# A change to a kernel

A Trainium2 kernel in raw Bass. Each change is traced through the code before it is run; then its result is given, and at the end why.

## The inputs

From the reference program:

~~~python
kernel_name = 'mk_prb_d2_jaxref_r8_58c9eb'
~~~

The reference program's inputs, by name, type and shape:

~~~text
L0_attn_hidden_states: float32 [2, 1024, 128]
L0_attn_q_w: float32 [768, 128]
L0_attn_k_w: float32 [768, 128]
L0_attn_v_w: float32 [192, 128]
L0_attn_a_w: float32 [6, 128]
L0_attn_b_w: float32 [6, 128]
L0_attn_g_w: float32 [192, 128]
L0_attn_o_w: float32 [128, 192]
L0_attn_conv_q_w: float32 [768, 4]
L0_attn_conv_k_w: float32 [768, 4]
L0_attn_conv_v_w: float32 [192, 4]
L0_attn_A_log: float32 [6]
L0_attn_dt_bias: float32 [6]
L0_attn_norm_weight: float32 [192]
L0_ffn_Wqkv: float32 [6, 128, 3072]
L0_ffn_q_scale: float32 [6, 64]
L0_ffn_k_scale: float32 [6, 64]
L0_ffn_Wo: float32 [6, 1024, 128]
L0_ffn_ln_g: float32 [6, 128]
L0_ffn_ln_b: float32 [6, 128]
L0_ffn_W1: float32 [6, 128, 682]
L0_ffn_b1: float32 [6, 682]
L0_ffn_W2: float32 [6, 341, 128]
L0_ffn_b2: float32 [6, 128]
L1_attn_Wq: float32 [128, 128]
L1_attn_bq: float32 [128]
L1_attn_Wk: float32 [128, 128]
L1_attn_bk: float32 [128]
L1_attn_Wv: float32 [128, 128]
L1_attn_bv: float32 [128]
L1_attn_Wo: float32 [128, 128]
L1_attn_bo: float32 [128]
L1_ffn_col_emb: float32 [16, 128]
L1_ffn_gate_w1: float32 [128, 64]
L1_ffn_gate_b1: float32 [64]
L1_ffn_gate_w2: float32 [64, 16]
L1_ffn_gate_b2: float32 [16]
L1_ffn_W_cols: float32 [16, 128, 32]
L1_ffn_b_cols: float32 [16, 32]
L1_ffn_proj_w: float32 [512, 128]
L1_ffn_proj_b: float32 [128]
L1_ffn_ln_g: float32 [128]
L1_ffn_ln_b: float32 [128]
~~~

## The kernel

This version passes the check below. Parts that the changes do not touch are left out, as marked.

~~~python
# ... lines 1 to 4 stand in the diff
F32 = mybir.dt.float32
BF16 = mybir.dt.bfloat16
I32 = mybir.dt.int32
ALU = mybir.AluOpType
ACT = mybir.ActivationFunctionType
AX = mybir.AxisListType.X
P = 128
BATCH, SEQ, D = 2, 1024, 128
NT = BATCH * SEQ // P
TB = SEQ // P
NEG = -1e30
EXP_MAX = 87.0
def buffers(nc, ctx):
    taken = []
    def sb(name, shape, dt=F32):
        return ctx.enter_context(nc.sbuf_tensor(name, shape, dt))
    def ps(name, shape, dt=F32):
        return ctx.enter_context(nc.psum_tensor(name, shape, dt))
    def sem(name):
        taken.append(nc.alloc_semaphore(name))
        return taken[-1]
    def clear():
        if taken:
            nc.clear_and_free_semaphores(taken)
            nc.all_engine_barrier()
    ctx.callback(clear)
    return sb, ps, sem
RSQRT_STEPS = 15
def rsqrt(eng, y, x, tmp, low, shift, done, n, tick):
    def step(ins, k):
        ins.then_inc(done, 1)
        eng.wait_ge(done, n + k)
        eng.sem_inc(tick, 1)
    step(eng.tensor_scalar(x, x, shift, low, ALU.add, ALU.max), 1)
    step(eng.tensor_scalar(y.bitcast(I32), x.bitcast(I32), -0.5, float(0x5F3759DF), ALU.mult, ALU.add), 2)
    step(eng.tensor_scalar(x, x, -0.5, None, ALU.mult), 3)
    for i in range(3):
        step(eng.tensor_tensor(tmp, y, y, ALU.mult), 4 * i + 4)
        step(eng.tensor_tensor(tmp, tmp, x, ALU.mult), 4 * i + 5)
        step(eng.tensor_scalar(tmp, tmp, 1.5, None, ALU.add), 4 * i + 6)
        last = eng.tensor_tensor(y, tmp, y, ALU.mult)
# ... lines 46 to 52 stand in the diff
        st = sb(tag + "_st", [P, NT, 6])
        mv = sb(tag + "_mv", [P, NT, 2])
# ... lines 55 to 63 stand in the diff
                dve.bn_stats(st[:, t, :], x[:, t, :]).then_inc(st_rdy, 1)
            dve.wait_ge(st_rdy, NT)
# ... lines 66 to 88 stand in the diff
                    mm = pe.transpose(tp[g % 2][:, k, :], xn[:, GT * g + k, :], ident[:])
                mm.then_inc(tp_done, 1)
        @block.scalar
        def _(act):
            for g in range(NT // GT):
# ... lines 94 to 100 stand in the diff
        vT = sb("vT", [P, len(VB), BATCH * SEQ])
        gate = sb("gate", [P, NT, VD])
        beta = sb("beta", [P, NT, GH])
        logdecay = sb("logdecay", [P, NT, GH])
        decay = sb("decay", [P, 3, NT, GH])
        rinv = sb("rinv", [P, 2 * GH, NT])
# ... lines 107 to 120 stand in the diff
KD, VD = GH * HK, GH * HV
VB = [(0, 128), (128, VD - 128)]
NBLK = 2 * GH + len(VB)
LEVELS = 7
FIRST, LAST = 4, LEVELS - 1
BLK = 1 << FIRST
PROBS = GH * P // BLK
# ... lines 128 to 143 stand in the diff
        zab = sb("d_zab", [P, NT, 2 * GH])
        za = sb("d_za", [P, NT, GH])
# ... lines 146 to 151 left out
        unit = sb("d_unit", [P, 4 * GH - 1])
        proj = [ps(f"d_proj{i}", [P, SEQ]) for i in range(2)]
# ... lines 154 to 160 stand in the diff
        raw_rdy = sem("d_raw_rdy")
        conv_rdy = sem("d_conv_rdy")
# ... lines 163 to 176 left out
        tick = {e: sem(f"d_tick_{e}") for e in ("pe", "act", "dve", "pool")}
        def rows(f):
            return P if f < 2 * GH else VB[f - 2 * GH][1]
        def convolved(f, b):
            if f < GH:
                return qT[:, f, bass.ds(b * SEQ, SEQ)]
            if f < 2 * GH:
# ... lines 184 to 195 stand in the diff
            pe.wait_ge(init, 1)
            with pe.Fori(0, BATCH) as b:
                for f in range(NBLK):
                    i = b * NBLK + f
                    m = rows(f)
                    pe.wait_ge(conv_rdy, i + 1)
                    pe.sem_inc(tick["pe"], 1)
# ... lines 203 to 207 left out
                    if f >= 2:
# ... lines 209 to 213 left out
                        for c in range(SEQ // 512):
                            mm = pe.matmul(norms[c][0:2 * GH, :], unit[:, 2 * GH - 1 - head:4 * GH - 1 - head],
                                           sqd[f % 2][:, 512 * c:512 * c + 512], start=(head == 0), stop=(head == 2 * GH - 1),
                                           skip_group_check=True)
# ... lines 218 to 335 left out
        def _(pool):
            pool.wait_ge(ssq_rdy, 1)
            flat = rinv[:].rearrange("p f t -> p (f t)")
            rsqrt(pool, flat, ssq[:], rs_tmp[:], 0.0, 1e-6, rinv_step, 0, tick["pool"])
            pool.wait_ge(rinv_step, RSQRT_STEPS)
            pool.tensor_scalar(rinv[:, 0:GH, :], rinv[:, 0:GH, :], float(HK) ** -0.5, None, ALU.mult).then_inc(rinv_rdy, 1)
            pool.wait_ge(rinv_rdy, 1)
def delta_chunks(nc, spare, ident, identb, kqT, vT, gate, beta, logdecay, rinv, decay, dram):
    with ExitStack() as ctx:
        sb, ps, sem = buffers(nc, ctx)
        tri = sb("c_tri", [P, 3, P])
# ... lines 347 to 376 left out
        t_ps = [ps(f"c_tps{a}", [P, 512]) for a in range(2)]
        g_ps = ps("c_gps", [P, 512])
        s_ps = ps("c_sps", [P, 512])
# ... lines 380 to 390 left out
        block = ctx.enter_context(nc.Block())
# ... lines 392 to 400 left out
        def heads(bank, n=P, k=HALF, at=0):
# ... lines 402 to 423 left out
        def _(sp):
            sp.dma_start(tri[:], dram["d_tri"]).then_inc(const_ld, 16)
            sp.dma_start(causal[:], dram["d_causal"]).then_inc(const_ld, 16)
            sp.dma_start(blocks[:], dram["d_blocks"][:, FIRST:LAST, :]).then_inc(const_ld, 16)
            sp.dma_start(eye[:], dram["ident"][0:BLK, 0:BLK].rearrange("(o i) c -> o i c", o=1).broadcast_to([PROBS, BLK, BLK]))\
              .then_inc(const_ld, 16)
            sp.wait_ge(cleared, 1)
            for i in range(2):
                sp.dma_start(rows_of(first_in[i]), inv[0][:]).then_inc(xo_done, 16)
            sp.wait_ge(xo_done, 32)
            for m in range(UNITS):
                sp.wait_ge(amt_rdy, PAIRS * m + PAIRS)
                if m >= 2:
                    sp.wait_ge(bm_ld, 16 * (m - 1))
                sp.dma_start(rows_of(lower_out[m % 2]), amt[m % 3][:, :, 0, :]).then_inc(ao_done, 16)
                sp.wait_ge(ao_done, 16 * (m + 1))
                if m >= 1:
                    sp.wait_ge(bx_rdy, m)
                sp.dma_start(bm[:], diagonal_of(lower_out[m % 2])).then_inc(bm_ld, 16)
                sp.wait_ge(bx_rdy, m + 1)
                if m >= 2:
                    sp.wait_ge(inv_ld, 16 * (m - 1))
                sp.dma_start(diagonal_of(first_in[m % 2]), bx[:]).then_inc(xo_done, 16)
                sp.wait_ge(xo_done, 32 + 16 * (m + 1))
                if m >= 2:
                    sp.wait_ge(u_done, at_level(m - 2, LAST, 1))
                    sp.wait_ge(tt_done, at_turn(m - 2, LAST - 1, 1))
                sp.dma_start(inv[m % 2][:], rows_of(first_in[m % 2])).then_inc(inv_ld, 16)
# ... lines 452 to 734 left out
        def _(pool):
# ... lines 736 to 781 left out
            gates = gate[:].rearrange("p t (h v) -> p t h v", h=GH)
            pool.tensor_tensor(gates, gates, r_q, ALU.mult).then_inc(scaled, 1)
            pool.wait_ge(small_rdy, 4)
            pool.wait_ge(scaled, 1)
            for s in range(-2, UNITS + 1):
# ... lines 787 to 796 left out
                        level(s + 1, l)
# ... lines 798 to 869 stand in the diff
    causal = np.where(t < r, np.float32(NEG), np.float32(0))
    blocks = np.stack([(r // (2 * n) == t // (2 * n)) & (t % (2 * n) >= n) & (r % (2 * n) < n)
                       for n in (1 << l for l in range(LEVELS))], 1).astype(np.float32)
    return np.ascontiguousarray(tri), causal, np.ascontiguousarray(blocks)
def pack_delta_weights(q_w, k_w, v_w, a_w, b_w, g_w, o_w, conv_q_w, conv_k_w, conv_v_w):
    w_qkv = np.ascontiguousarray(np.concatenate([q_w, k_w, v_w], 0).T)
    w_abg = np.ascontiguousarray(np.concatenate([a_w, b_w, g_w], 0).T)
    conv = np.zeros((NBLK * P, KCONV), np.float32)
    conv[0:2 * KD + VD] = np.concatenate([conv_q_w, conv_k_w, conv_v_w], 0)
    wo = np.zeros((len(VB) * P, D), np.float32)
# ... lines 880 to 882 left out
DEPTH, HEADS, DH, WIN = 6, 16, 64, 32
INNER = HEADS * DH
DFF = int(D * 4 * 2 / 3)
HP = HEADS // 2
NWIN = P // WIN
FB = [(0, 128), (128, 128), (256, DFF - 256)]
# ... lines 889 to 895 left out
WPARTS = [(0, 1300), (1300, 2600), (2600, 3900), (3900, NWC)]
TILES = DEPTH * NT
GT = 4
# ... lines 899 to 908 left out
def local_layers(nc, x, h0, ident, identb, dram):
    with ExitStack() as ctx:
        sb, ps, sem = buffers(nc, ctx)
# ... lines 912 to 916 left out
        sq = sb("l_sq", [P, 2, 512])
# ... lines 918 to 923 left out
        qT = [sb(f"l_qT{i}", [P, HP, P]) for i in range(2)]
        kT = sb("l_kT", [P, HP, WIN + 2 * P])
# ... lines 926 to 933 left out
        oT = sb("l_oT", [P, HP, P])
        xt = sb("l_xt", [P, GT, D])
        st = sb("l_st", [P, GT, 6])
        mv = sb("l_mv", [P, GT, 2])
        shift = sb("l_shift", [P, GT])
        xn = sb("l_xn", [P, GT, D])
        xnT = sb("l_xnT", [P, 512])
# ... lines 941 to 944 left out
        A = [ps(f"l_A{i}", [P, 512]) for i in range(2)]
        S = ps("l_S", [P, HEADS, 2 * WIN])
        T = [ps(f"l_T{i}", [P, 512]) for i in range(2)]
        O = [ps(f"l_O{i}", [P, 512]) for i in range(2)]
        const_ld = sem("l_const_ld")
        w_ld = [sem(f"l_w_ld{i}") for i in range(2)]
# ... lines 951 to 957 left out
        s_done, mx_rdy, sd_rdy, e_rdy, rs_sum, rs_rdy, p_rdy = (sem("l_" + s) for s in (
            "s_done", "mx_rdy", "sd_rdy", "e_rdy", "rs_sum", "rs_rdy", "p_rdy"))
        v_done, v_rdy, vw_rdy = (sem("l_" + s) for s in ("v_done", "v_rdy", "vw_rdy"))
        pT_done, pT_rdy, pv_done, oS_rdy, oT_done, oT_rdy, y_done, h_rdy = (sem("l_" + s) for s in (
            "pT_done", "pT_rdy", "pv_done", "oS_rdy", "oT_done", "oT_rdy", "y_done", "h_rdy"))
        x_done, x_rdy, st_rdy, mv_rdy, var_rdy, xn_rdy, xnT_done, xnT_rdy = (sem("l_" + s) for s in (
            "x_done", "x_rdy", "st_rdy", "mv_rdy", "var_rdy", "xn_rdy", "xnT_done", "xnT_rdy"))
        g_done, gl_rdy, a_done, u_rdy, f_done, f_rdy, edge_rdy, side_rdy = (sem("l_" + s) for s in (
            "g_done", "gl_rdy", "a_done", "u_rdy", "f_done", "f_rdy", "edge_rdy", "side_rdy"))
        shift_rdy = sem("l_shift_rdy")
        back_done, back_rdy = sem("l_back_done"), sem("l_back_rdy")
        block = ctx.enter_context(nc.Block())
# ... lines 970 to 977 left out
        def w_need(layer):
            return 16 * len(WPARTS) * (layer // 2 + 1)
# ... lines 980 to 982 left out
        def _(sp):
            def weights(layer, part):
                c0, c1 = WPARTS[part]
                sp.dma_start(wts[layer % 2][:, c0:c1], dram["l_wts"][layer, :, c0:c1]).then_inc(w_ld[layer % 2], 16)
            def tables(layer):
                sp.dma_start(tab[layer % 2][:], dram["l_tables"]).then_inc(tab_ld[layer % 2], 16)
                sp.dma_start(scales[layer % 2][:].rearrange("p a d -> p (a d)"),
                             dram["l_scales"][layer:layer + 1].broadcast_to([P, 4 * DH])).then_inc(tab_ld[layer % 2], 16)
            def spread_values(m):
# ... lines 992 to 997 left out
                for e in range(2):
                    r = DH * e
                    if m % TB:
# ... lines 1001 to 1003 left out
                    if e == 0:
# ... lines 1005 to 1016 stand in the diff
            for n in range(FIRST_SLOT, LAST_SLOT + 1):
# ... lines 1018 to 1027 left out
        def _(pe):
            def project(m, j):
                i = 4 * m + j
                if j == 0:
                    if m % NT == 0:
                        pe.wait_ge(w_ld[(m // NT) % 2], w_need(m // NT))
                    if m >= NT:
                        k = m // GT - 4
                        pe.wait_ge(f_rdy, k + 1)
                        if k % 2 == 1:
                            pe.wait_ge(side_rdy, k // 2 + 1)
                if i >= 2:
                    pe.wait_ge(sq_rdy, i - 1)
                    pe.wait_ge(rope_rdy, i - 1)
                pe.matmul(A[j % 2][:], cols(m), w_of(m)[:, C_QKV + 512 * j:C_QKV + 512 * j + 512],
                          start=True, stop=True).then_inc(pq_done, 1)
# ... lines 1044 to 1249 left out
        def _(act):
# ... lines 1251 to 1297 left out
            def keep_x(k):
                act.wait_ge(x_done, k + 1)
                act.wait_ge(xn_rdy, k)
                act.activation(xt[:].rearrange("p a d -> p (a d)"), O[0][:], ACT.Copy).then_inc(x_rdy, 1)
            def keep_norm(k):
# ... lines 1303 to 1305 left out
                act.activation(xnT[:], O[0][:], ACT.Identity, scale=w[:, C_LN:C_LN + 1], bias=w[:, C_LN + 1:C_LN + 2]).then_inc(xnT_rdy, 1)
            def normed(n, k):
                act.wait_ge(shift_rdy, k + 1)
                act.wait_ge(xnT_done, k)
                for i in range(GT):
                    c = 2 * HEADS + i
                    last = act.activation(xn[:, i, :], xt[:, i, :], ACT.Identity, scale=rn[n % 2][:, c:c + 1], bias=shift[:, i:i + 1])
                last.then_inc(xn_rdy, 1)
            def gelu(k, i):
                cn = FB[i][1]
                act.wait_ge(g_done, 3 * k + i + 1)
                act.wait_ge(u_rdy, 3 * k)
# ... lines 1318 to 1325 stand in the diff
                act.activation(H[0:DH, b, c:c + 512], banks[g][0:DH, :], ACT.Copy).then_inc(h0_rdy, 1)
            for n in range(FIRST_SLOT, LAST_SLOT + 1):
                if group_at(n, 3) is not None:
                    gelu(group_at(n, 3), 2)
                if has(n + 2):
# ... lines 1331 to 1337 stand in the diff
                    keep_pT(n - 1, 1)
                    keep_pT(n - 1, 0)
# ... lines 1340 to 1599 left out
def local_layer_constants():
# ... lines 1601 to 1606 left out
    scale = np.concatenate([base[None, :] ** power[:, None]] * 2, -1).astype(np.float32)
# ... lines 1608 to 1613 left out
    first = (np.arange(2)[None, :, None] == 1) & (np.arange(P)[:, None, None] < WIN) & (j < WIN)
# ... lines 1615 to 1623 left out
    for f, (c0, cn) in enumerate(FB):
# ... lines 1625 to 1631 left out
AH, AD = 16, D // 16
SPAN = 3 * P
# ... lines 1634 to 1640 stand in the diff
        wo = sb("a_wo", [P, D])
        bias = sb("a_bias", [P, 2 * QUADS])
        bias_q = sb("a_bias_q", [P, QUADS])
        row_b = sb("a_row_b", [P, 2, D])
        mask = sb("a_mask", [P, SPAN])
        qT = sb("a_qT", [P, QUADS, NT * P])
        kT = sb("a_kT", [P, QUADS, NT * P])
# ... lines 1648 to 1651 left out
        oS = sb("a_oS", [P, 512])
# ... lines 1653 to 1662 stand in the diff
            "pv_done oS_rdy ot_done inv_rdy on_rdy onT_done onT_rdy y_done x_rdy").split())
        NC = NT * P // 512
        loads = ((w[:], "a_w"), (wo[:], "a_wo"), (bias[:], "a_bias"), (mask[:], "a_mask"))
# ... lines 1666 to 1671 stand in the diff
        def near(t):
            return -1 if t % TB else 0, 1 if t % TB < TB - 1 else 0
# ... lines 1674 to 1676 left out
        def around(t):
            lo, hi = near(t)
# ... lines 1679 to 1687 stand in the diff
                j, g = h // GROUP, h % GROUP
                r, (c0, c1) = slice(VW * g, VW * g + VW), cols(t)
                n = AH * t + h
                if n >= GROUP:
                    pe.wait_ge(mx_rdy, n - GROUP + 1)
# ... lines 1693 to 1789 left out
            def weights(t, h):
                c0, c1 = cols(t)
                if t >= RING:
                    past = t - RING
                    act.wait_ge(pv_done, 2 * (past + near(past)[1]) + (1 if h < AH // 2 else 2))
                act.wait_ge(t_done, AH * t + h + 1)
                act.activation(pT[t % RING][:, h, c0:c1], t_ps[h % 2][:, c0:c1], ACT.Exp).then_inc(p_rdy, 1)
# ... lines 1797 to 1872 left out
        def _(pool):
            pool.memset(v[:], 1.0).then_inc(init, 1)
            pool.wait_ge(w_ld, LOADED)
            pool.tensor_tensor(x[:], x[:], row_b[:, 1:2, :].to_broadcast([P, NT, D]), ALU.add).then_inc(bo_rdy, 1)
            def clear(t, j):
                lo, hi = near(t)
                heads = slice(GROUP * j, GROUP * j + GROUP)
                pool.wait_ge(p_rdy, AH * t + GROUP * j + GROUP)
                if lo == -1:
                    part = pT[t % RING][:, heads, 0:P]
                    last = pool.affine_select(out=part, in_=part, pattern=[[0, GROUP], [1, P]], compare_op=ALU.is_ge, fill=0.0,
                                              base=0, channel_multiplier=-1)
                if hi == 1:
                    part = pT[t % RING][:, heads, 2 * P:3 * P]
                    last = pool.affine_select(out=part, in_=part, pattern=[[0, GROUP], [-1, P]], compare_op=ALU.is_ge, fill=0.0,
                                              base=0, channel_multiplier=1)
                last.then_inc(sel_rdy, 1)
            for t in range(NT):
                for j in range(QUADS):
                    clear(t, j)
def pack_attention_weights(Wq, Wk, Wv, Wo, bq, bk):
    def spread(m):
# ... lines 1895 to 1905 left out
NCOL, NNEU = 16, 32
# ... lines 1907 to 1924 stand in the diff
        xsq = sb("m_xsq", [P, NT, D])
        xss, xrs, xtm = (sb("m_" + n, [P, NT]) for n in ("xss", "xrs", "xtm"))
        hT = sb("m_hT", [GATE_H + 1, NT * P])
        cT = sb("m_cT", [P, CB, NT * P])
        sg, lg, ex, ca = (sb("m_" + n, [P, NT, NCOL]) for n in ("sg", "lg", "ex", "ca"))
# ... lines 1930 to 1934 left out
        mv = sb("m_mv", [P, NT, 2])
        var, rstd, rtm, shift, magic = (sb("m_" + n, [P, NT]) for n in ("var", "rstd", "rtm", "shift", "magic"))
        gp = [ps(f"m_gp{i}", [P, 512]) for i in range(4)]
# ... lines 1938 to 1947 stand in the diff
        NGELU = NG * (1 + CB)
# ... lines 1949 to 1957 stand in the diff
        def row(i, n):
# ... lines 1959 to 1968 stand in the diff
                  .then_inc(stored, 16)
            sp.wait_ge(stored, 16 * NG)
        @block.tensor
        def _(pe):
            def project(n, lhs, m, g):
                if n >= 4:
                    pe.wait_ge(g_rdy, n - 3)
                pe.matmul(gp[n % 4][0:m, :], lhs, xnT[:, 512 * g:512 * g + 512], start=True, stop=True).then_inc(g_done, 1)
# ... lines 1977 to 1986 left out
            def mix(g):
                pe.wait_ge(comb_rdy, CB * (g + 1))
                if g >= 2:
                    pe.wait_ge(y_rdy, g - 1)
                for k in range(4):
                    t = 4 * g + k
                    for c in range(CB):
# ... lines 1994 to 2007 stand in the diff
            mm.then_inc(gat_done, 1)
            pe.wait_ge(embT_rdy, 1)
            for t in range(NT):
                mm = pe.matmul(sim[:, t, :], xnT[:, P * t:P * t + P], embT[:], start=True, stop=True, skip_group_check=True)
            mm.then_inc(sim_done, 1)
            for g in range(1, NG):
                columns(g)
            pe.wait_ge(g_rdy, NGELU)
            pe.wait_ge(step, MIX_STEPS)
            for g in range(NG):
# ... lines 2018 to 2024 stand in the diff
                if g + 1 < NG:
                    spread_out(g + 1)
# ... lines 2027 to 2037 stand in the diff
                act.activation(cT[:, c, 512 * g:512 * g + 512], gp[n % 4][:], ACT.Gelu, bias=bcol[:, c:c + 1]).then_inc(g_rdy, 1)
            for g in range(NG):
                act.wait_ge(g_done, g + 1)
                act.activation(hT[0:GATE_H, 512 * g:512 * g + 512], gp[g][0:GATE_H, :], ACT.Gelu, bias=bcol[0:GATE_H, CB:CB + 1])\
                   .then_inc(g_rdy, 1)
            for c in range(CB):
                column(NG + c)
            act.wait_ge(embT_done, 1)
            act.activation(embT[:], yp[0][:, 0:NCOL], ACT.Copy).then_inc(embT_rdy, 1)
# ... lines 2047 to 2049 left out
            act.activation(sg[:], sg[:], ACT.Exp, scale=-1.0).then_inc(act_step, 1)
# ... lines 2051 to 2054 left out
            for g in range(NG):
                act.wait_ge(wT_done, g + 1)
                act.activation(wT[:, 512 * g:512 * g + 512], gp[g][:], ACT.Copy).then_inc(wT_rdy, 1)
            for a, (g0, g1) in enumerate(PARTS):
                act.wait_ge(shift_rdy, a + 1)
                for t in range(4 * g0, 4 * g1):
                    act.activation(y[:, t, :], y[:, t, :], ACT.Identity, bias=shift[:, t:t + 1], scale=rstd[:, t:t + 1]).then_inc(z_rdy, 1)
        @block.vector
        def _(dve):
            dve.tensor_tensor(xsq[:], xn[:], xn[:], ALU.mult).then_inc(xss_rdy, 1)
# ... lines 2065 to 2071 stand in the diff
            dve.wait_ge(xss_rdy, 1)
            dve.tensor_reduce(xss[:], xsq[:], AX, ALU.add).then_inc(xss_rdy, 1)
            dve.wait_ge(ers_step, RSQRT_STEPS)
            dve.tensor_scalar(emb[:], emb[:], ers[:], None, ALU.mult).then_inc(ers_step, 1)
# ... lines 2076 to 2081 left out
            dve.wait_ge(gat_done, 1)
            link(dve.tensor_scalar(sg[:], gat[:], -EXP_MAX, None, ALU.max))
            dve.wait_ge(sim_done, 1)
            dve.wait_ge(xrs_step, RSQRT_STEPS)
# ... lines 2086 to 2156 left out
        def _(pool):
            pool.wait_ge(ess_rdy, 1)
            rsqrt(pool, ers[:], ess[:], etm[:], 1e-24, 0.0, ers_step, 0, ptick)
# ... lines 2160 to 2166 stand in the diff
def pack_mixture_weights(W_cols, b_cols, gate_b1, gate_w2, gate_b2, proj_w, proj_b, ln_g, ln_b):
    w = np.ascontiguousarray(W_cols.transpose(1, 0, 2).reshape(D, NCOL * NNEU))
    pw = np.ascontiguousarray(proj_w.reshape(CB, P, D).transpose(1, 0, 2))
    bcol = np.zeros((P, CB + 1), np.float32)
    bcol[:, 0:CB] = b_cols.reshape(CB, P).T
    bcol[0:GATE_H, CB] = gate_b1
    return w, pw, bcol, np.concatenate([gate_w2, gate_b2[None]]), np.concatenate([proj_b, ln_g, ln_b])[None]
def mixture_constants():
    block, col = np.arange(P)[:, None] // STRIP, np.arange(P)[:, None] % STRIP
    spread = (NCOL // CB * block + np.arange(P)[None, :] // NNEU == col).astype(np.float32)
    return spread, np.arange(NCOL, 0, -1, dtype=np.float32)[None]
def program(nc, dram):
    with ExitStack() as ctx:
        sb, ps, sem = buffers(nc, ctx)
        x = sb("x", [P, NT, D])
        xn = sb("xn", [P, NT, D])
# ... lines 2183 to 2202 stand in the diff
           L0_ffn_b2, L1_attn_Wq, L1_attn_bq, L1_attn_Wk, L1_attn_bk, L1_attn_Wv, L1_attn_bv, L1_attn_Wo, L1_attn_bo,
           L1_ffn_col_emb, L1_ffn_gate_w1, L1_ffn_gate_b1, L1_ffn_gate_w2, L1_ffn_gate_b2, L1_ffn_W_cols, L1_ffn_b_cols,
           L1_ffn_proj_w, L1_ffn_proj_b, L1_ffn_ln_g, L1_ffn_ln_b):
    import concourse.bacc as bacc
    from concourse.bass_utils import run_bass_kernel_spmd
    import ml_dtypes
    A = np.ascontiguousarray
    bf16 = ml_dtypes.bfloat16
    w_qkv, w_abg, w_conv, wo = pack_delta_weights(*[A(a) for a in (
        L0_attn_q_w, L0_attn_k_w, L0_attn_v_w, L0_attn_a_w, L0_attn_b_w, L0_attn_g_w, L0_attn_o_w,
        L0_attn_conv_q_w, L0_attn_conv_k_w, L0_attn_conv_v_w)])
    tri, causal, blocks = delta_constants()
# ... lines 2215 to 2220 left out
    m_w, m_pw, m_bcol, m_gw2, m_rows = pack_mixture_weights(*[A(a) for a in (
        L1_ffn_W_cols, L1_ffn_b_cols, L1_ffn_gate_b1, L1_ffn_gate_w2, L1_ffn_gate_b2, L1_ffn_proj_w, L1_ffn_proj_b, L1_ffn_ln_g, L1_ffn_ln_b)])
    m_spread, m_order = mixture_constants()
# ... lines 2224 to 2233 left out
    dram = {k: nc.dram_tensor("in_" + k, a.shape, mybir.dt.from_np(a.dtype), kind="ExternalInput").ap() for k, a in arrays.items()}
# ... lines 2235 to 2238 left out
~~~

## The check

Each version is built for the chip and then run in the instruction-level simulator with its race detector on. The run must end, and the outputs must be finite and agree with the reference within bounds. A version can fail by a data race, a semaphore race, a deadlock, NaN or inf, wrong values, a read of memory that it has not written, or a refusal by the build. The simulator fills memory that was never written with NaN and refuses most reads of bytes that still belong to an earlier tile.

## Change 1, to the kernel above

~~~diff
--- before.py
+++ after.py
@@ -1,4 +1,5 @@
 from contextlib import ExitStack
+from dataclasses import dataclass
 import numpy as np
 import concourse.bass as bass
 from concourse import mybir
@@ -46,7 +47,7 @@
         if i < 2:
             step(last, 4 * i + 7)
     last.then_inc(done, 1)
-def normalise(nc, x, xn, xnT, ident, tag):
+def normalise(nc, x, xn, xnT, ident, tag, begin_loads):
     GT = 4
     with ExitStack() as ctx:
         sb, ps, sem = buffers(nc, ctx)
@@ -55,9 +56,12 @@
         rstd = sb(tag + "_rstd", [P, NT])
         tmp = sb(tag + "_tmp", [P, NT])
         tp = [ps(f"{tag}_tp{i}", [P, GT, P]) for i in range(2)]
-        st_rdy, mv_rdy, rs_rdy, centred, xn_rdy, tp_done, xnT_rdy, tick = (sem(f"{tag}_{s}") for s in (
-            "st_rdy", "mv_rdy", "rs_rdy", "centred", "xn_rdy", "tp_done", "xnT_rdy", "tick"))
+        st_rdy, mv_rdy, rs_rdy, xn_rdy, tp_done, xnT_rdy, tick = (sem(f"{tag}_{s}") for s in (
+            "st_rdy", "mv_rdy", "rs_rdy", "xn_rdy", "tp_done", "xnT_rdy", "tick"))
         block = ctx.enter_context(nc.Block())
+        @block.sync
+        def _(sp):
+            begin_loads(sp)
         @block.vector
         def _(dve):
             for t in range(NT):
@@ -66,23 +70,14 @@
             for t in range(NT):
                 dve.bn_aggr(mv[:, t, :], st[:, t, :]).then_inc(mv_rdy, 1)
             dve.wait_ge(mv_rdy, NT)
-            for g in range(NT // GT):
-                s = slice(GT * g, GT * g + GT)
-                dve.tensor_tensor(xn[:, s, :], x[:, s, :], mv[:, s, 0:1].to_broadcast([P, GT, D]), ALU.subtract).then_inc(centred, 1)
+            rsqrt(dve, rstd[:], mv[:, :, 1], tmp[:], 0.0, 1e-5, rs_rdy, 0, tick)
             dve.wait_ge(rs_rdy, RSQRT_STEPS)
-            for g in range(NT // GT):
-                s = slice(GT * g, GT * g + GT)
-                dve.wait_ge(centred, g + 1)
-                dve.tensor_tensor(xn[:, s, :], xn[:, s, :],
-                                  rstd[:, s].rearrange("p (t o) -> p t o", o=1).to_broadcast([P, GT, D]), ALU.mult).then_inc(xn_rdy, 1)
-        @block.gpsimd
-        def _(pool):
-            pool.wait_ge(mv_rdy, NT)
-            rsqrt(pool, rstd[:], mv[:, :, 1], tmp[:], 0.0, 1e-5, rs_rdy, 0, tick)
+            for t in range(NT):
+                dve.tensor_scalar(xn[:, t, :], x[:, t, :], mv[:, t, 0:1], rstd[:, t:t + 1], ALU.subtract, ALU.mult).then_inc(xn_rdy, 1)
         @block.tensor
         def _(pe):
             for g in range(NT // GT):
-                pe.wait_ge(xn_rdy, g + 1)
+                pe.wait_ge(xn_rdy, GT * g + GT)
                 if g >= 2:
                     pe.wait_ge(xnT_rdy, g - 1)
                 for k in range(GT):
@@ -94,7 +89,7 @@
                 act.wait_ge(tp_done, g + 1)
                 act.activation(xnT(GT * g, GT), tp[g % 2][:].rearrange("p t q -> p (t q)"), ACT.Copy).then_inc(xnT_rdy, 1)
             act.wait_ge(xnT_rdy, NT // GT)
-def gated_delta(nc, x, xn, ident, identb, dram):
+def gated_delta(nc, x, xn, ident, identb, dram, load_inputs):
     with ExitStack() as ctx:
         sb, ps, sem = buffers(nc, ctx)
         kqT = sb("kqT", [P, 2, GH, BATCH * SEQ])
@@ -107,14 +102,32 @@
         cleared = sem("cleared")
         with ExitStack() as first:
             xnT = first.enter_context(nc.sbuf_tensor("xnT", [P, BATCH, KCONV - 1 + SEQ], F32))
+            wsb, _, wsem = buffers(nc, first)
+            w_qkv = wsb("d_w_qkv", [P, 2 * KD + VD])
+            w_abg = wsb("d_w_abg", [P, 2 * GH + VD])
+            w_conv = wsb("d_w_conv", [P, NBLK, KCONV])
+            dt_bias = wsb("d_dt_bias", [P, GH])
+            a_log = wsb("d_a_log", [P, GH])
+            tri = wsb("d_tri", [P, 3, P])
+            w_ld = wsem("d_w_ld")
+            def load_weights(sp):
+                for dst, src in ((w_qkv[:], dram["d_w_qkv"]), (w_abg[:], dram["d_w_abg"]), (w_conv[:], dram["d_w_conv"]),
+                                 (dt_bias[:], dram["d_dt_bias"].broadcast_to([P, GH])),
+                                 (a_log[:], dram["d_a_log"].broadcast_to([P, GH])), (tri[:], dram["d_tri"])):
+                    sp.dma_start(dst, src).then_inc(w_ld, 16)
             with nc.Block() as block:
-                @block.vector
-                def _(dve):
-                    dve.memset(xnT[:, :, 0:KCONV - 1], 0.0)
-                    dve.memset(vT[:], 0.0).then_inc(cleared, 1)
-                    dve.wait_ge(cleared, 1)
-            normalise(nc, x, xn, lambda t, n: xnT[:, t // TB, KCONV - 1 + P * (t % TB):KCONV - 1 + P * (t % TB + n)], ident, "n0")
-            delta_inputs(nc, ident, xnT, kqT[:, 1], kqT[:, 0], vT, gate, (beta, logdecay), rinv, decay, dram)
+                @block.sync
+                def _(sp):
+                    load_inputs(sp)
+                @block.gpsimd
+                def _(pool):
+                    pool.memset(xnT[:, :, 0:KCONV - 1], 0.0)
+                    pool.memset(vT[:], 0.0).then_inc(cleared, 1)
+                    pool.wait_ge(cleared, 1)
+            normalise(nc, x, xn, lambda t, n: xnT[:, t // TB, KCONV - 1 + P * (t % TB):KCONV - 1 + P * (t % TB + n)], ident, "n0",
+                      load_weights)
+            delta_inputs(nc, ident, xnT, kqT[:, 1], kqT[:, 0], vT, gate, (beta, logdecay), rinv, decay,
+                         (w_qkv, w_abg, w_conv, dt_bias, a_log, tri, w_ld))
         delta_chunks(nc, x[:].rearrange("p t d -> p (t d)"), ident, identb, kqT, vT, gate, beta, logdecay, rinv, decay, dram)
         delta_outputs(nc, x, ident, gate, dram)
 GH, HK, HV, KCONV = 6, 128, 32, 4
@@ -128,16 +141,11 @@
 SMALL = NT * GH
 SERIES = range(15, 1, -2)
 GATE_G = 13 + len(SERIES)
-def delta_inputs(nc, ident, xnT, qT, kT, vT, gate, beta, rinv, decay, dram):
+def delta_inputs(nc, ident, xnT, qT, kT, vT, gate, beta, rinv, decay, weights):
     beta, logdecay = beta
     with ExitStack() as ctx:
         sb, ps, sem = buffers(nc, ctx)
-        w_qkv = sb("d_w_qkv", [P, 2 * KD + VD])
-        w_abg = sb("d_w_abg", [P, 2 * GH + VD])
-        w_conv = sb("d_w_conv", [P, NBLK, KCONV])
-        dt_bias = sb("d_dt_bias", [P, GH])
-        a_log = sb("d_a_log", [P, GH])
-        tri = sb("d_tri", [P, 3, P])
+        w_qkv, w_abg, w_conv, dt_bias, a_log, tri, w_ld = weights
         conv = [sb(f"d_conv{i}", [P, SEQ]) for i in range(2)]
         sqd = [sb(f"d_sqd{i}", [P, SEQ]) for i in range(2)]
         rs_tmp = sb("d_rs_tmp", [P, 2 * GH * NT])
@@ -154,7 +162,6 @@
         norms = [ps(f"d_norms{i}", [P, 512]) for i in range(2)]
         zp = [ps(f"d_zp{i}", [P, 512]) for i in range(2)]
         sums = norms[1]
-        w_ld = sem("d_w_ld")
         init = sem("d_init")
         unit_rdy = sem("d_unit_rdy")
         proj_done = sem("d_proj_done")
@@ -184,12 +191,6 @@
                 return kT[:, f - GH, bass.ds(b * SEQ, SEQ)]
             return vT[0:rows(f), f - 2 * GH, bass.ds(b * SEQ, SEQ)]
         block = ctx.enter_context(nc.Block())
-        @block.sync
-        def _(sp):
-            for dst, src in ((w_qkv[:], dram["d_w_qkv"]), (w_abg[:], dram["d_w_abg"]), (w_conv[:], dram["d_w_conv"]),
-                             (dt_bias[:], dram["d_dt_bias"].broadcast_to([P, GH])),
-                             (a_log[:], dram["d_a_log"].broadcast_to([P, GH])), (tri[:], dram["d_tri"])):
-                sp.dma_start(dst, src).then_inc(w_ld, 16)
         @block.tensor
         def _(pe):
             pe.wait_ge(w_ld, 96)
@@ -798,72 +799,81 @@
                 if has(s - 1):
                     gated(s - 1)
 def delta_outputs(nc, x, ident, og, dram):
+    PAIR, QUAD = 2, 4
     with ExitStack() as ctx:
         sb, ps, sem = buffers(nc, ctx)
-        nw = sb("o_nw", [P, VD])
+        nw = sb("o_nw", [P, len(VB)])
         wo = sb("o_wo", [P, len(VB), D])
         sq = [sb(f"o_sq{i}", [P, VD]) for i in range(2)]
         ms = sb("o_ms", [P, NT])
         rstd = sb("o_rstd", [P, NT])
         tmp = sb("o_tmp", [P, NT])
-        on = [sb(f"o_on{i}", [P, VD]) for i in range(2)]
-        oT = [sb(f"o_oT{i}", [P, len(VB), P]) for i in range(2)]
-        tp = [ps(f"o_tp{i}", [P, 512]) for i in range(2)]
-        yp = [ps(f"o_yp{i}", [P, 512]) for i in range(2)]
-        x_ld, w_ld, ms_rdy, rs_rdy, on_rdy, tp_done, oT_rdy, y_done, x_rdy, tick = (sem("o_" + s) for s in (
-            "x_ld", "w_ld", "ms_rdy", "rs_rdy", "on_rdy", "tp_done", "oT_rdy", "y_done", "x_rdy", "tick"))
+        oT = [sb(f"o_oT{i}", [P, PAIR, len(VB), P]) for i in range(3)]
+        tp = [ps(f"o_tp{i}", [P, PAIR, len(VB), P]) for i in range(3)]
+        yp = [ps(f"o_yp{i}", [P, QUAD, D]) for i in range(NT // QUAD)]
+        x_ld, w_ld, wo_rdy, ms_rdy, rs_rdy, tp_done, oT_rdy, y_done, x_rdy, tick = (sem("o_" + s) for s in (
+            "x_ld", "w_ld", "wo_rdy", "ms_rdy", "rs_rdy", "tp_done", "oT_rdy", "y_done", "x_rdy", "tick"))
         block = ctx.enter_context(nc.Block())
         @block.sync
         def _(sp):
-            sp.dma_start(nw[:], dram["d_nw"].broadcast_to([P, VD])).then_inc(w_ld, 16)
             sp.dma_start(wo[:], dram["d_wo"]).then_inc(w_ld, 16)
-        @block.scalar
-        def _(act):
-            act.dma_start(x[:], dram["x"].rearrange("(t p) d -> p t d", p=P)).then_inc(x_ld, 16)
+            for c, (c0, cn) in enumerate(VB):
+                sp.dma_start(nw[0:cn, c:c + 1], dram["d_nw"][:, c0:c0 + cn].rearrange("o d -> d o")).then_inc(w_ld, 16)
+            sp.dma_start(x[:], dram["x"].rearrange("(t p) d -> p t d", p=P)).then_inc(x_ld, 16)
+        @block.vector
+        def _(dve):
             for t in range(NT):
                 if t >= 2:
-                    act.wait_ge(ms_rdy, t - 1)
-                act.activation(sq[t % 2][:], og[:, t, :], ACT.Square, scale=float(VD) ** -0.5, accum_out=ms[:, t:t + 1]).then_inc(ms_rdy, 1)
-            for t in range(NT):
-                act.wait_ge(tp_done, t + 1)
-                for c, (c0, cn) in enumerate(VB):
-                    last = act.activation(oT[t % 2][0:cn, c, :], tp[t % 2][0:cn, P * c:P * c + P], ACT.Copy)
-                last.then_inc(oT_rdy, 1)
-        @block.gpsimd
-        def _(pool):
-            pool.wait_ge(ms_rdy, NT)
-            rsqrt(pool, rstd[:], ms[:], tmp[:], 0.0, 1e-5, rs_rdy, 0, tick)
-        @block.vector
-        def _(dve):
-            dve.wait_ge(w_ld, 32)
+                    dve.wait_ge(ms_rdy, t - 1)
+                dve.tensor_tensor_reduce(sq[t % 2][:], og[:, t, :], og[:, t, :], 1.0 / VD, 0.0, ALU.mult, ALU.add,
+                                         accum_out=ms[:, t:t + 1]).then_inc(ms_rdy, 1)
             dve.wait_ge(rs_rdy, RSQRT_STEPS)
             dve.wait_ge(x_ld, 16)
             for t in range(NT):
-                if t >= 2:
-                    dve.wait_ge(tp_done, t - 1)
-                dve.scalar_tensor_tensor(on[t % 2][:], og[:, t, :], rstd[:, t:t + 1], nw[:], ALU.mult, ALU.mult).then_inc(on_rdy, 1)
-                if t >= 1:
-                    dve.wait_ge(y_done, t)
-                    dve.tensor_tensor(x[:, t - 1, :], x[:, t - 1, :], yp[(t - 1) % 2][:, 0:D], ALU.add).then_inc(x_rdy, 1)
-            dve.wait_ge(y_done, NT)
-            dve.tensor_tensor(x[:, NT - 1, :], x[:, NT - 1, :], yp[(NT - 1) % 2][:, 0:D], ALU.add).then_inc(x_rdy, 1)
+                dve.wait_ge(y_done, t + 1)
+                dve.scalar_tensor_tensor(x[:, t, :], yp[t // QUAD][:, t % QUAD, :], rstd[:, t:t + 1], x[:, t, :], ALU.mult, ALU.add)\
+                   .then_inc(x_rdy, 1)
             dve.wait_ge(x_rdy, NT)
+        @block.gpsimd
+        def _(pool):
+            pool.wait_ge(w_ld, 16 * (1 + len(VB)))
+            for c, (c0, cn) in enumerate(VB):
+                pool.tensor_scalar(wo[0:cn, c, :], wo[0:cn, c, :], nw[0:cn, c:c + 1], None, ALU.mult).then_inc(wo_rdy, 1)
+            pool.wait_ge(ms_rdy, NT)
+            rsqrt(pool, rstd[:], ms[:], tmp[:], 0.0, 1e-5, rs_rdy, 0, tick)
+        @block.scalar
+        def _(act):
+            for u in range(NT // PAIR):
+                act.wait_ge(tp_done, u + 1)
+                if u >= 3:
+                    act.wait_ge(y_done, PAIR * (u - 2))
+                for c, (c0, cn) in enumerate(VB):
+                    last = act.activation(oT[u % 3][0:cn, :, c, :], tp[u % 3][0:cn, :, c, :], ACT.Copy)
+                last.then_inc(oT_rdy, 1)
         @block.tensor
         def _(pe):
-            pe.wait_ge(w_ld, 32)
-            for t in range(NT):
-                pe.wait_ge(on_rdy, t + 1)
-                if t >= 2:
-                    pe.wait_ge(oT_rdy, t - 1)
-                for c, (c0, cn) in enumerate(VB):
-                    mm = pe.transpose(tp[t % 2][0:cn, P * c:P * c + P], on[t % 2][:, c0:c0 + cn], ident[:])
+            def turn(u):
+                if u >= 3:
+                    pe.wait_ge(oT_rdy, u - 2)
+                for k in range(PAIR):
+                    for c, (c0, cn) in enumerate(VB):
+                        mm = pe.transpose(tp[u % 3][0:cn, k, c, :], og[:, PAIR * u + k, c0:c0 + cn], ident[:])
                 mm.then_inc(tp_done, 1)
-                pe.wait_ge(oT_rdy, t + 1)
-                if t >= 2:
-                    pe.wait_ge(x_rdy, t - 1)
-                for c, (c0, cn) in enumerate(VB):
-                    mm = pe.matmul(yp[t % 2][:, 0:D], oT[t % 2][0:cn, c, :], wo[0:cn, c, :], start=(c == 0), stop=(c == 1))
-                mm.then_inc(y_done, 1)
+            def project(u):
+                pe.wait_ge(oT_rdy, u + 1)
+                for k in range(PAIR):
+                    t = PAIR * u + k
+                    for c, (c0, cn) in enumerate(VB):
+                        mm = pe.matmul(yp[t // QUAD][:, t % QUAD, :], oT[u % 3][0:cn, k, c, :], wo[0:cn, c, :], start=(c == 0),
+                                       stop=(c == 1), skip_group_check=True)
+                    mm.then_inc(y_done, 1)
+            turn(0)
+            turn(1)
+            pe.wait_ge(wo_rdy, len(VB))
+            for u in range(NT // PAIR):
+                if u + 2 < NT // PAIR:
+                    turn(u + 2)
+                project(u)
 def delta_constants():
     r, t = np.arange(P)[:, None], np.arange(P)[None, :]
     tri = np.stack([r <= t, r > t, np.ones((P, P), bool)], 1).astype(np.float32)
@@ -1005,12 +1015,10 @@
                         sp.dma_start(vw[p][r:r + DH, 3, :], vn[p][DH:P, e, :]).then_inc(vw_rdy, 16)
                     else:
                         sp.dma_start(vw[p][r:r + DH, 1, :], vn[p][0:DH, e, :]).then_inc(vw_rdy, 16)
-            weights(0, 0)
+            for part in range(4):
+                weights(0, part)
             tables(0)
-            weights(0, 1)
             sp.dma_start(maskb[:], dram["l_mask"]).then_inc(const_ld, 16)
-            for part in (2, 3):
-                weights(0, part)
             tables(1)
             for part in range(4):
                 weights(1, part)
@@ -1318,8 +1326,6 @@
                 act.activation(gl[0:cn, i, :], O[i % 2][0:cn, :], ACT.Gelu,
                                bias=wts[(k // 4) % 2][0:cn, C_B1 + i:C_B1 + i + 1]).then_inc(gl_rdy, 1)
             banks = (T[0], T[1], O[0], O[1])
-            act.wait_ge(w_ld[0], w_need(0))
-            act.wait_ge(w_ld[1], w_need(1))
             for g in range(4):
                 b, c = group_cols(g)
                 act.wait_ge(h0_done, g + 1)
@@ -1331,7 +1337,7 @@
                     square(n + 2, 1)
                 if group_at(n, 2) is not None:
                     k = group_at(n, 2)
-                    if k % 4 == 0 and k >= 8:
+                    if k % 4 == 0:
                         act.wait_ge(w_ld[(k // 4) % 2], w_need(k // 4))
                     keep_norm(k)
                 if has(n - 1):
@@ -1634,7 +1640,7 @@
 QUADS, GROUP = 4, 4
 VW, VS = 32, 16
 RING = 3
-def windowed_attention(nc, x, xnT, ident, dram):
+def windowed_attention(nc, x, xn, xnT, ident, dram, load_mixture):
     with ExitStack() as ctx:
         sb, ps, sem = buffers(nc, ctx)
         w = sb("a_w", [P, 2 * QUADS + 1, D])
@@ -1653,10 +1659,6 @@
         inv = sb("a_inv", [P, AH])
         on = sb("a_on", [P, D])
         onT = sb("a_onT", [P, P])
-        s_ps = [ps(f"a_s{i}", [P, 512]) for i in range(GROUP)]
-        t_ps = [ps(f"a_t{i}", [P, 512]) for i in range(2)]
-        m_ps = ps("a_m", [P, 512])
-        o_ps = ps("a_o", [P, 512])
         (w_ld, init, bo_rdy, bq_rdy, proj_done, q_rdy, k_rdy, v_done, v_rdy, s_done, mx_rdy, nm_done, qa_rdy, t_done, p_rdy, sel_rdy,
          pv_done, oS_rdy, ot_done, inv_rdy, on_rdy, onT_done, onT_rdy, y_done, x_rdy) = (sem("a_" + s) for s in (
             "w_ld init bo_rdy bq_rdy proj_done q_rdy k_rdy v_done v_rdy s_done mx_rdy nm_done qa_rdy t_done p_rdy sel_rdy "
@@ -1666,6 +1668,15 @@
         LOADED = 16 * (len(loads) + 1)
         TURNED, VALUED = 2, 4
         STEPS = NT + VALUED
+        def load_weights(sp):
+            for dst, name in loads:
+                sp.dma_start(dst, dram[name]).then_inc(w_ld, 16)
+            sp.dma_start(row_b[:].rearrange("p a d -> p (a d)"), dram["a_row_b"].broadcast_to([P, 2 * D])).then_inc(w_ld, 16)
+        normalise(nc, x, xn, lambda t, n: xnT[:, P * t:P * (t + n)], ident, "n1", load_weights)
+        s_ps = [ps(f"a_s{i}", [P, 512]) for i in range(GROUP)]
+        t_ps = [ps(f"a_t{i}", [P, 512]) for i in range(2)]
+        m_ps = ps("a_m", [P, 512])
+        o_ps = ps("a_o", [P, 512])
         block = ctx.enter_context(nc.Block())
         def has(t):
             return 0 <= t < NT
@@ -1679,9 +1690,7 @@
             return slice(P * (t + lo), P * (t + hi + 1))
         @block.sync
         def _(sp):
-            for dst, name in loads:
-                sp.dma_start(dst, dram[name]).then_inc(w_ld, 16)
-            sp.dma_start(row_b[:].rearrange("p a d -> p (a d)"), dram["a_row_b"].broadcast_to([P, 2 * D])).then_inc(w_ld, 16)
+            load_mixture(sp)
         @block.tensor
         def _(pe):
             def scores(t, h):
@@ -1907,18 +1916,44 @@
 GATE_H = D // 2
 CB = NCOL * NNEU // P
 STRIP = P // CB
-def column_mixture(nc, x, xn, xnT, ident, dram):
+@dataclass
+class Mixture:
+    w: object
+    pw: object
+    gw1: object
+    gw2: object
+    bcol: object
+    rows: object
+    emb: object
+    spread: object
+    order: object
+    loaded: object
+    load: object
+def mixture_weights(nc, ctx, dram):
+    sb, ps, sem = buffers(nc, ctx)
+    w = sb("m_w", [P, CB * P])
+    pw = sb("m_pw", [P, CB, D])
+    gw1 = sb("m_gw1", [P, GATE_H])
+    gw2 = sb("m_gw2", [GATE_H + 1, NCOL])
+    bcol = sb("m_bcol", [P, CB + 1])
+    rows = sb("m_rows", [P, 3, D])
+    emb = sb("m_emb", [NCOL, D])
+    spread = sb("m_spread", [P, P])
+    order = sb("m_order", [P, NCOL])
+    loaded = sem("m_loaded")
+    def load(sp):
+        for dst, name in ((gw1[:], "m_gw1"), (w[:], "m_w"), (bcol[:], "m_bcol"), (emb[:], "m_emb"), (gw2[:], "m_gw2"),
+                          (pw[:], "m_pw"), (spread[:], "m_spread")):
+            sp.dma_start(dst, dram[name]).then_inc(loaded, 16)
+        sp.dma_start(order[:], dram["m_order"].broadcast_to([P, NCOL])).then_inc(loaded, 16)
+        sp.dma_start(rows[:].rearrange("p a d -> p (a d)"), dram["m_rows"].broadcast_to([P, 3 * D])).then_inc(loaded, 16)
+    return Mixture(w, pw, gw1, gw2, bcol, rows, emb, spread, order, loaded, load)
+def column_mixture(nc, x, xn, xnT, ident, dram, mixture):
     with ExitStack() as ctx:
         sb, ps, sem = buffers(nc, ctx)
-        w = sb("m_w", [P, CB * P])
-        pw = sb("m_pw", [P, CB, D])
-        gw1 = sb("m_gw1", [P, GATE_H])
-        gw2 = sb("m_gw2", [GATE_H + 1, NCOL])
-        bcol = sb("m_bcol", [P, CB + 1])
-        rows = sb("m_rows", [P, 3, D])
-        emb = sb("m_emb", [NCOL, D])
-        spread = sb("m_spread", [P, P])
-        order = sb("m_order", [P, NCOL])
+        w, pw, gw1, gw2, bcol = mixture.w, mixture.pw, mixture.gw1, mixture.gw2, mixture.bcol
+        rows, emb, spread, order, loaded = mixture.rows, mixture.emb, mixture.spread, mixture.order, mixture.loaded
+        LOADED = 16 * 9
         embT = sb("m_embT", [P, NCOL])
         esq = sb("m_esq", [NCOL, D])
         ess, ers, etm = (sb("m_" + n, [NCOL, 1]) for n in ("ess", "ers", "etm"))
@@ -1938,10 +1973,10 @@
         sim = ps("m_sim", [P, NT, NCOL])
         gat = ps("m_gat", [P, NT, NCOL])
         yp = [ps(f"m_yp{i}", [P, 512]) for i in range(2)]
-        (first_ld, gate_ld, late_ld, emb_step, ess_rdy, ers_step, embT_done, embT_rdy, xss_rdy, xrs_step, g_done, g_rdy, sim_done, gat_done,
+        (emb_step, ess_rdy, ers_step, embT_done, embT_rdy, xss_rdy, xrs_step, g_done, g_rdy, sim_done, gat_done,
          step, act_step, wT_done, wT_rdy, sp_done, comb_rdy, y_done, biased, y_rdy, st_rdy, mv_rdy, rs_step, shift_rdy, z_rdy, out_step,
          out_rdy, stored, init, ptick) = (sem("m_" + s) for s in (
-            "first_ld gate_ld late_ld emb_step ess_rdy ers_step embT_done embT_rdy xss_rdy xrs_step g_done g_rdy sim_done gat_done "
+            "emb_step ess_rdy ers_step embT_done embT_rdy xss_rdy xrs_step g_done g_rdy sim_done gat_done "
             "step act_step wT_done wT_rdy sp_done comb_rdy y_done biased y_rdy st_rdy mv_rdy rs_step shift_rdy z_rdy out_step "
             "out_rdy stored init ptick").split())
         NG = NT * P // 512
@@ -1949,9 +1984,6 @@
         MIX_EX, MIX_STEPS = 7, 15
         ROOTS = 11
         PARTS = ((0, 3), (3, 4))
-        first = ((gw1[:], "m_gw1"), (w[:], "m_w"), (bcol[:], "m_bcol"))
-        gates = ((emb[:], "m_emb"), (gw2[:], "m_gw2"))
-        late = ((pw[:], "m_pw"), (spread[:], "m_spread"))
         block = ctx.enter_context(nc.Block())
         def over(small, n):
             return small.rearrange("p (t o) -> p t o", o=1).to_broadcast([P, small.shape[1], n])
@@ -1959,10 +1991,6 @@
             return rows[:, i:i + 1, :].to_broadcast([P, n, D])
         @block.sync
         def _(sp):
-            for dst, name in first:
-                sp.dma_start(dst, dram[name]).then_inc(first_ld, 16)
-            for dst, name in late:
-                sp.dma_start(dst, dram[name]).then_inc(late_ld, 16)
             for g in range(NG):
                 sp.wait_ge(out_rdy, g + 1)
                 sp.dma_start(dram["out"].rearrange("(t p) d -> p t d", p=P)[:, 4 * g:4 * g + 4, :], x[:, 4 * g:4 * g + 4, :])\
@@ -1994,14 +2022,13 @@
                         mm = pe.matmul(yp[g % 2][:, D * k:D * k + D], cT[:, c, P * t:P * t + P], pw[:, c, :], start=(c == 0),
                                        stop=(c == CB - 1), skip_group_check=True)
                 mm.then_inc(y_done, 1)
-            pe.wait_ge(first_ld, 16 * len(first))
+            pe.wait_ge(loaded, LOADED)
             for g in range(NG):
                 project(g, gw1[:], GATE_H, g)
             columns(0)
             pe.wait_ge(ers_step, RSQRT_STEPS + 1)
             pe.transpose(yp[0][:, 0:NCOL], emb[:], ident[0:NCOL, 0:NCOL]).then_inc(embT_done, 1)
             pe.wait_ge(g_rdy, NG)
-            pe.wait_ge(gate_ld, 16 * (len(gates) + 2))
             pe.wait_ge(init, 1)
             for t in range(NT):
                 mm = pe.matmul(gat[:, t, :], hT[:, P * t:P * t + P], gw2[:], start=True, stop=True, skip_group_check=True)
@@ -2018,7 +2045,6 @@
                 for k in range(4):
                     mm = pe.transpose(gp[g][:, P * k:P * k + P], strips[:, 4 * g + k, :, :].rearrange("p a b -> p (a b)"), ident[:])
                 mm.then_inc(wT_done, 1)
-            pe.wait_ge(late_ld, 16 * len(late))
             pe.wait_ge(wT_rdy, NG)
             spread_out(0)
             for g in range(NG):
@@ -2027,11 +2053,7 @@
                 mix(g)
         @block.scalar
         def _(act):
-            for dst, name in gates:
-                act.dma_start(dst, dram[name]).then_inc(gate_ld, 16)
-            act.dma_start(order[:], dram["m_order"].broadcast_to([P, NCOL])).then_inc(gate_ld, 16)
-            act.dma_start(rows[:].rearrange("p a d -> p (a d)"), dram["m_rows"].broadcast_to([P, 3 * D])).then_inc(gate_ld, 16)
-            act.wait_ge(first_ld, 16 * len(first))
+            act.wait_ge(loaded, LOADED)
             def column(n):
                 g, c = (n - NG) // CB, (n - NG) % CB
                 act.wait_ge(g_done, n + 1)
@@ -2065,7 +2087,7 @@
             dve.memset(hT[GATE_H:GATE_H + 1, :], 1.0)
             dve.memset(strips[:], 0.0)
             dve.memset(magic[:], float(0x5F3759DF - (1 << 30) - (1 << 22))).then_inc(init, 1)
-            dve.wait_ge(gate_ld, 16 * (len(gates) + 2))
+            dve.wait_ge(loaded, LOADED)
             dve.tensor_tensor(esq[:], emb[:], emb[:], ALU.mult).then_inc(emb_step, 1)
             dve.wait_ge(emb_step, 1)
             dve.tensor_reduce(ess[:], esq[:], AX, ALU.add).then_inc(ess_rdy, 1)
@@ -2160,7 +2182,7 @@
             pool.wait_ge(ers_step, RSQRT_STEPS)
             pool.wait_ge(xss_rdy, 2)
             rsqrt(pool, xrs[:], xss[:], xtm[:], 1e-24, 0.0, xrs_step, 0, ptick)
-            pool.wait_ge(gate_ld, 16 * (len(gates) + 2))
+            pool.wait_ge(loaded, LOADED)
             pool.wait_ge(xrs_step, RSQRT_STEPS)
             pool.tensor_tensor(xn[:], xn[:], row(0, NT), ALU.add).then_inc(biased, 1)
             pool.tensor_tensor(x[:], x[:], row(2, NT), ALU.add).then_inc(biased, 1)
@@ -2183,20 +2205,18 @@
         ident = sb("ident", [P, P])
         identb = sb("identb", [P, P], BF16)
         loaded = sem("loaded")
-        with nc.Block() as block:
-            @block.sync
-            def _(sp):
-                for dst, src in ((x[:], dram["x"].rearrange("(t p) d -> p t d", p=P)), (ident[:], dram["ident"]),
-                                 (identb[:], dram["identb"])):
-                    sp.dma_start(dst, src).then_inc(loaded, 16)
-                sp.wait_ge(loaded, 48)
-        gated_delta(nc, x, xn, ident, identb, dram)
+        def load_inputs(sp):
+            for dst, src in ((x[:], dram["x"].rearrange("(t p) d -> p t d", p=P)), (ident[:], dram["ident"]),
+                             (identb[:], dram["identb"])):
+                sp.dma_start(dst, src).then_inc(loaded, 16)
+            sp.wait_ge(loaded, 48)
+        gated_delta(nc, x, xn, ident, identb, dram, load_inputs)
         local_layers(nc, x, xn, ident, identb, dram)
         with ExitStack() as second:
             xnT = second.enter_context(nc.sbuf_tensor("xnT2", [P, NT * P], F32))
-            normalise(nc, x, xn, lambda t, n: xnT[:, P * t:P * (t + n)], ident, "n1")
-            windowed_attention(nc, x, xnT, ident, dram)
-            column_mixture(nc, x, xn, xnT, ident, dram)
+            mixture = mixture_weights(nc, second, dram)
+            windowed_attention(nc, x, xn, xnT, ident, dram, mixture.load)
+            column_mixture(nc, x, xn, xnT, ident, dram, mixture)
 def kernel(L0_attn_hidden_states, L0_attn_q_w, L0_attn_k_w, L0_attn_v_w, L0_attn_a_w, L0_attn_b_w, L0_attn_g_w, L0_attn_o_w,
            L0_attn_conv_q_w, L0_attn_conv_k_w, L0_attn_conv_v_w, L0_attn_A_log, L0_attn_dt_bias, L0_attn_norm_weight,
            L0_ffn_Wqkv, L0_ffn_q_scale, L0_ffn_k_scale, L0_ffn_Wo, L0_ffn_ln_g, L0_ffn_ln_b, L0_ffn_W1, L0_ffn_b1, L0_ffn_W2,
~~~

### Trace

1. Hunks in order.
- Import of `dataclass`.
- `normalise`: new `begin_loads(sp)`; `centred` dropped; `rsqrt` moves from Pool to DVE; one fused `tensor_scalar` per tile; the PE wait on `xn_rdy` becomes `GT * g + GT`.
- `gated_delta`: the delta weights and `w_ld` move into scope `first`; the input load joins the memset block; the memsets move to Pool.
- `delta_inputs`: takes the weights as an argument and loses its sync section.
- `delta_outputs`: rewritten. `nw` becomes `[P, 2]` and is folded into `wo`; `oT` and `tp` get three slots; `yp` becomes four tiles `[P, 4, 128]`; new semaphore `wo_rdy`; `rstd` is applied after the projection.
- `local_layers`: SP load order changes; two ACT `w_ld` waits go; the wait before `keep_norm` loses `k >= 8`.
- `windowed_attention`: calls `normalise` itself, PSUM is allocated after it, SP issues the mixture loads.
- `column_mixture`, `program`: `first_ld`, `gate_ld`, `late_ld` merge into `loaded`.

2. `normalise`. DVE: 16 `bn_aggr` raise `mv_rdy` to 16, and `dve.wait_ge(mv_rdy, NT)` precedes `rsqrt`. Each `step` waits for its own count 1 to 14; `last.then_inc(done, 1)` gives 15, met by `dve.wait_ge(rs_rdy, RSQRT_STEPS)`. Does `rsqrt` damage the mean? It overwrites `mv[:, :, 1]` only; the mean is column 0. The second step computes on I32 views in fp32 on DVE, which is inexact above 2^24, but it is a seed followed by three Newton rounds. Both pointer scalars of the fused op are fp32 in SBUF from partition 0. `xn_rdy` now rises once per tile: g=0 needs 4, g=3 needs 16 = NT. The counts agree.

3. Early weight loads. `load_weights` issues six DMAs, 96 in all, and `pe.wait_ge(w_ld, 96)` remains. The destinations are allocated in `first` before `normalise` and are not touched by it. `w_ld` is freed by the callback on `first`, after `delta_inputs` returns. The waits of other engines on `w_ld` lie in lines 218 to 335, which are left out. `sp.wait_ge(loaded, 48)` and `pool.wait_ge(cleared, 1)` close the first block. The same holds for `a_w_ld`: four loads plus `row_b` give 80 = `LOADED`.

4. `delta_outputs`, space. `tp`: 2 × 2 × 128 × 4 B = 2048 B, three banks. `yp`: 4 × 128 × 4 B = 2048 B, `NT // QUAD` = 4 banks. Seven of eight banks fit. VD = 6 × 32 = 192, so VB = [(0,128), (128,64)].

5. `nw` and `wo`. Three DMAs on `w_ld` give 48 = `16 * (1 + len(VB))`, a wait for the full total. The column loads write `nw[0:128, 0]` and `nw[0:64, 1]`, and Pool reads exactly those. These DMAs move one element per partition; whether the builder accepts the `"o d -> d o"` source, the Trainium skill does not say, beyond one descriptor per element. Pool increments `wo_rdy` twice; `pe.wait_ge(wo_rdy, len(VB))` stands before the first `project`. The algebra holds: rstd[t] · Σ og·(nw·wo) equals the old product.

6. Mean of squares. `sq[t % 2]` is reused behind `dve.wait_ge(ms_rdy, t - 1)`: t=2 waits for 1, t=15 for 14. Pool waits for 16 before reading `ms`. `tensor_tensor_reduce` is new in `delta_outputs`, and its signature is not described; no finding can rest on it.

7. `tp` and `oT` rings. `turn(u)` writes bank `u % 3`; `turn(3)` waits `oT_rdy` ≥ 1, the copy of u=0, and `turn(7)` waits 5, the copy of u=4 in the same slot 1. ACT at u waits `tp_done` ≥ u+1, incremented on the last transpose of the turn; the Trainium skill, PSUM — Partial Sum Buffer, states that matmuls start and complete in program order. While ACT reads slot u, PE can write only slots of u+1 and u+2. ACT overwrites `oT[0]` at u=3 after `y_done` ≥ 2, the end of `project(0)`; u=7 needs 10, the end of `project(4)`. A cycle? PE order is turn 0, 1, 2, project 0, turn 3, project 1; ACT at u=3 needs turn 3 and project 0, both free of ACT u=3. These rings close. ACT reads `[0:cn, :, c, :]`, which the transposes wrote.

8. `yp`. Tiles t=0..3 share bank `yp[0]`, columns 128·(t % 4). Each `start=True` clears the bits of the bank, but the groups run one after the other, so finished sums keep their data. Is the DVE read kept off the bank while PE writes it? PE: `project(0)` does t=0 (`y_done` = 1), then at once t=1 into `yp[0][:, 1, :]`, with no wait inside the `k` loop. DVE at t=0: `dve.wait_ge(y_done, t + 1)` passes at 1 and reads `yp[0][:, 0, :]` on all 128 partitions. The matmuls of t=1, 2, 3 write the same bank and quadrants. The old `pe.wait_ge(x_rdy, t - 1)` is gone and PE waits on no DVE semaphore in this block. The earlier DVE waits, `rs_rdy` ≥ 15 and `x_ld` ≥ 16, come from Pool and DMA, whose chains (`ms_rdy`, `w_ld`) carry no PE increment. So the read at t=0 is unordered against the writes of t=1..3; likewise t=5 (`y_done` ≥ 6) against t=6, 7 in `yp[1]`, and t=14 against t=15 in `yp[3]`. Only t % 4 = 3 is safe. The same page of the Trainium skill states that a different address in the same bank and quadrant still collides, and that guarding goes by bank, not address. The old code gave each tile in flight a bank of its own. This is an unordered PSUM bank conflict, even though the `rsqrt` chain may delay DVE in time.

9. `local_layers`. Group k=0 now waits `w_ld[0]` ≥ `w_need(0)` = 64, k=4 waits `w_ld[1]` ≥ 64, k=8 waits 128, each before `keep_norm(k)`. `gelu(k, 2)` reads `wts` at stage 3 of the group and also waits `g_done`. Other ACT reads of `wts` would be in lines left out. The SP reorder changes no total.

10. Attention and mixture. PSUM: `normalise` frees its two banks before 4 + 2 + 1 + 1 = 8 are taken. Mixture loads: seven plus `order` plus `rows` = 9, 144 = `LOADED`. PE waits for it first, which covers the removed `gate_ld` and `late_ld` waits; ACT, DVE and Pool wait for the same total before `bcol`, `emb`, `rows`. The mixture weights add about 6.8 KiB per partition during attention; the total cannot be formed from the printed lines.

11. Weighing. The semaphore counts and rings of steps 2, 3, 5, 7, 9 and 10 close. The `yp` read of step 8 lacks an ordering in the program text on every schedule, although the bytes are disjoint and an actual overlap depends on timing. A refusal by the build would come earlier but rests on unseen builder behaviour. The forecast is a data race: DVE reading `yp[0][:, 0, :]` against PE writing later tiles of that bank.

Verdict before the run: it fails with a data race (chance of passing: 27 in 100).

### Result

The version failed with a data race.

~~~text
PsumBankConflict: PSUM bank conflict (core 0): DVE READ(o_yp0) and the earlier PE WRITE(o_yp0) both use PSUM bank 3, partitions 0-31, and nothing orders them: the earlier instruction is PE instruction #1810 and engine DVE is only synchronized with PE instructions through #1801.
Prior Instruction I-6881 :  PE Matmult out=[dt.float32@o_yp0_set+384:[[512, 128], [1, 128]]] in=[dt.float32@o_wo_set:[[256, 128], [1, 128]], dt.float32@o_oT1_set+256:[[512, 128], [1, 128]]] start_tensor_calc=True stop_tensor_calc=False tile_size=(128, 128) tile_position=(0, 0) 
Current Instruction I-6741 : DVE TensorScalarPtr wait:S[o_y_done]>=1 out=[dt.float32@x_set:[[2048, 128], [1, 128]]] in=[dt.float32@o_yp0_set:[[512, 128], [1, 128]], dt.float32@o_rstd_set:[[16, 128], [1, 1]], dt.float32@x_set:[[2048, 128], [1, 128]]] op0=AluOpType.mult reverse0=False op1=AluOpType.add reverse1=False apply_transpose=False is_tensor_scalar_addr=False is_scalar_tensor_tensor=True is_tensor_tensor_scan=False negate_second_output=False  update:S[o_x_rdy]++1
~~~

## Trying a fix

Step 8 found this: DVE reads `o_yp0` after `o_y_done` >= 1, synchronized through PE #1801, while PE #1810 writes offset 384, tile t=3, in bank 3. The repair tried orders each read after its bank's last matmul; delaying DVE keeps four-tile banks and adds no PE wait.

~~~diff
--- before.py
+++ after.py
@@ -831,5 +831,5 @@
             dve.wait_ge(x_ld, 16)
             for t in range(NT):
-                dve.wait_ge(y_done, t + 1)
+                dve.wait_ge(y_done, QUAD * (t // QUAD) + QUAD)
                 dve.scalar_tensor_tensor(x[:, t, :], yp[t // QUAD][:, t % QUAD, :], rstd[:, t:t + 1], x[:, t, :], ALU.mult, ALU.add)\
                    .then_inc(x_rdy, 1)
~~~

The waits become 4, 8, 12 and 16, each reached by the last matmul of its bank, and no bank is written again in the block. PE and ACT wait on nothing DVE raises after these waits, so no cycle arises, and 16 equals NT. Space is unchanged. The remaining risk is a fault in a later phase, such as the moved weight loads or attention's added buffers, which the first stop hid. A pass is likely. Chance of passing: 86 in 100.

The patched version passed the check.

The run confirms that waits of 4, 8, 12 and 16 order every read of `yp` after its bank's last matmul; the patched version was not run on a chip. It cures the fault. It gives up the overlap of DVE with the rest of the same bank's matmuls, while the four-tile banks stay. A PE wait on `x_rdy` before the next tile of a bank would also serve, with the old DVE wait.

## Why change 1 failed

The rule comes from the Trainium skill, PSUM — Partial Sum Buffer: two engines on one bank and quadrant collide even at different addresses, so guarding goes by bank and quadrant. Before the change each tile in flight had a bank of its own: DVE read `yp[(t - 1) % 2]` behind `dve.wait_ge(y_done, t)`, and PE reused a bank behind `pe.wait_ge(x_rdy, t - 1)`. On a chip an overlap in time raises `PSUM_COLLISION` and mostly gives the reader wrong data; whether it overlaps there is not run.

The trace in hindsight. Step 8 decided it, and it holds. One figure is off: the nine mixture tensors of step 10 take 7060 B per partition, about 6.9 KiB, not 6.8 KiB; nothing rests on it. Recounted and confirmed: seven banks, 48, 96, 80, 144. The patched version keeps every other changed line, so its pass of the check, build and simulator, settles the doubts on the `"o d -> d o"` load (step 5), `tensor_tensor_reduce` (step 6) and SBUF space (step 10). Steps 3 and 9 rested on left-out lines for the other `w_ld` waits and ACT reads of `wts`, and said so; the same pass shows no race there. The trace named no second fault.

To carry over. When a change packs several matmul outputs into the same quadrants of one PSUM bank, check that the reader's wait counts up to the last matmul into that bank, or that PE waits for the reader, since a wait for the reader's own columns leaves the bank shared.
